# A change to a kernel

A Trainium2 kernel in raw Bass for eight cores. Each change is traced through the code before it is run; then its result is given, and at the end why.

## The inputs

From the reference program:

~~~python
kernel_name = 'mk_seq_postln_d1_jaxref_1024_683f3a'
def setup_inputs(seed: int = 0):
    np.random.seed(seed)
    _w = jnp.asarray
    def _L0_attn_setup():
        import jax, jax.numpy as jnp
        import numpy as np
        DIM = 1024
        NUM_HEADS = 16
        NUM_KV_HEADS = 2
        HEAD_DIM = DIM // NUM_HEADS
        REPEATS = NUM_HEADS // NUM_KV_HEADS
        WINDOW = 256
        HALF = WINDOW // 2
        BATCH, SEQ = (2, 2048)
        key = jax.random.key(seed)
        ks = jax.random.split(key, 9)
        sc = 1.0 / np.sqrt(DIM)
        return {'x': jax.random.normal(ks[0], (BATCH, SEQ, DIM), jnp.float32), 'Wq': jax.random.normal(ks[1], (DIM, NUM_HEADS * HEAD_DIM), jnp.float32) * sc, 'bq': jax.random.normal(ks[2], (NUM_HEADS * HEAD_DIM,), jnp.float32) * 0.01, 'Wk': jax.random.normal(ks[3], (DIM, NUM_KV_HEADS * HEAD_DIM), jnp.float32) * sc, 'bk': jax.random.normal(ks[4], (NUM_KV_HEADS * HEAD_DIM,), jnp.float32) * 0.01, 'Wv': jax.random.normal(ks[5], (DIM, NUM_KV_HEADS * HEAD_DIM), jnp.float32) * sc, 'bv': jax.random.normal(ks[6], (NUM_KV_HEADS * HEAD_DIM,), jnp.float32) * 0.01, 'Wo': jax.random.normal(ks[7], (DIM, DIM), jnp.float32) * sc, 'bo': jax.random.normal(ks[8], (DIM,), jnp.float32) * 0.01}
    _L0_attn_in = _L0_attn_setup()
    def _L0_ffn_setup():
        import jax, jax.numpy as jnp
        import numpy as np
        DIM = 1024
        def _reference_tuple_inner(x, W_r, W_k, W_v, mu_r, mu_k):
            B, T, C = x.shape
            x_prev = jnp.concatenate([jnp.zeros((B, 1, C), x.dtype), x[:, :-1, :]], axis=1)
            xr = mu_r * x + (1.0 - mu_r) * x_prev
            xk = mu_k * x + (1.0 - mu_k) * x_prev
            r = jax.nn.sigmoid(jnp.einsum('btc,dc->btd', xr, W_r))
            k = jnp.einsum('btc,dc->btd', xk, W_k)
            k_act = jnp.square(jax.nn.relu(k))
            out = r * jnp.einsum('btc,dc->btd', k_act, W_v)
            new_state = x[:, -1, :]
            return (out, new_state)
        key = jax.random.key(seed)
        ks = jax.random.split(key, 6)
        B, T, C = (8, 2048, DIM)
        x = jax.random.normal(ks[0], (B, T, C), dtype=jnp.float32)
        s = 1.0 / np.sqrt(C)
        W_r = jax.random.uniform(ks[1], (C, C), jnp.float32, -s, s)
        W_k = jax.random.uniform(ks[2], (C, C), jnp.float32, -s, s)
        W_v = jax.random.uniform(ks[3], (C, C), jnp.float32, -s, s)
        mu_r = jax.random.uniform(ks[4], (C,), jnp.float32)
        mu_k = jax.random.uniform(ks[5], (C,), jnp.float32)
        return {'x': x, 'W_r': W_r, 'W_k': W_k, 'W_v': W_v, 'mu_r': mu_r, 'mu_k': mu_k}
    _L0_ffn_in = _L0_ffn_setup()
    _d = {
        "L0_attn_x": _L0_attn_in["x"],
        "L0_attn_Wq": _L0_attn_in["Wq"],
        "L0_attn_bq": _L0_attn_in["bq"],
        "L0_attn_Wk": _L0_attn_in["Wk"],
        "L0_attn_bk": _L0_attn_in["bk"],
        "L0_attn_Wv": _L0_attn_in["Wv"],
        "L0_attn_bv": _L0_attn_in["bv"],
        "L0_attn_Wo": _L0_attn_in["Wo"],
        "L0_attn_bo": _L0_attn_in["bo"],
        "L0_ffn_W_r": _L0_ffn_in["W_r"],
        "L0_ffn_W_k": _L0_ffn_in["W_k"],
        "L0_ffn_W_v": _L0_ffn_in["W_v"],
        "L0_ffn_mu_r": _L0_ffn_in["mu_r"],
        "L0_ffn_mu_k": _L0_ffn_in["mu_k"],
    }
    _x0 = _d["L0_attn_x"]
    _d["L0_attn_x"] = jax.random.normal(jax.random.fold_in(jax.random.key(seed), 1), (4, 4096, 1024), dtype=_x0.dtype)
    del _x0
    return _d
~~~

## The kernel

This version passes the check below. Lines that stand in the diff are not repeated here, as marked.

~~~python
import numpy as np
import concourse.bass as bass
import concourse.mybir as mybir
from concourse.bass_utils import run_bass_kernel_spmd
from contextlib import ExitStack
F32 = mybir.dt.float32
BF16 = mybir.dt.bfloat16
AF = mybir.ActivationFunctionType
ALU = mybir.AluOpType
D = 1024
KC = 8
B_ = 4
# ... lines 13 to 29 stand in the diff
        slot_units[n].append(len(units))
        units.append(u)
# ... lines 32 to 50 stand in the diff
            put(n, ("k", h, u[1]) if u[0] == "k" else (u[0], 2 * h + u[1], u[2]))
    return units, slot_units
UNITS, SLOT = plan_units()
INDEX = {u: k for k, u in enumerate(UNITS)}
BY_ACT = "KVqkr"
ACT_COUNT, DVE_COUNT = [], []
for _u in UNITS:
    ACT_COUNT.append((ACT_COUNT[-1] if ACT_COUNT else 0) + (_u[0] in BY_ACT))
    DVE_COUNT.append((DVE_COUNT[-1] if DVE_COUNT else 0) + (_u[0] not in BY_ACT))
def build_nc():
    nc = bass.Bass("TRN2", target_bir_lowering=False)
    st = ExitStack()
    def dram(name, shape, kind="ExternalInput"):
        return nc.dram_tensor(name, shape, F32, kind=kind)
    def sb(name, shape, dt=BF16):
        return st.enter_context(nc.sbuf_tensor(name, shape, dt))
    def sem(name):
        return st.enter_context(nc.semaphore(name))
    xt_in = [dram("xt%d" % g, [4, 128, 2, XW[g]]) for g in range(5)]
    xres = dram("xres", [NT * 128, D])
    wq_in = dram("wq", [4, 128, KC, 256])
    wk_in = dram("wk", [128, KC, 128])
    wv_in = dram("wv", [128, KC, 128])
    wo_in = dram("wo", [KC, 128, D])
    wr_in = dram("wr", [KC, 128, D])
    wkf_in = dram("wkf", [KC, 128, D])
# ... lines 77 to 83 stand in the diff
    bufq = sb("bufq", [128, KC, D])
    w16k = sb("w16k", [128, KC, 128])
    w16v = sb("w16v", [128, KC, 128])
    w16o = sb("w16o", [128, KC, D])
    w16r = sb("w16r", [128, KC, D])
    w16kf = sb("w16kf", [128, KC, D])
# ... lines 90 to 115 stand in the diff
    psc = st.enter_context(nc.psum_tensor("psc", [128, 4, 512], F32))
# ... lines 117 to 122 stand in the diff
    th = [bufq[:, 4 + 2 * h:6 + 2 * h, :].bitcast(F32).rearrange("p a b -> p (a b)") for h in range(2)]
    bq_s, bk_s, bv_s = cols[:, 0:8], cols[:, 8:9], cols[:, 9:10]
    m_lo, m_hi = cols[:, 10:11], cols[:, 11:12]
    mur_s, muk_s = cols[:, 12:20], cols[:, 20:28]
    d_cols, d_mask, d_ident, d_bo = sem("d_cols"), sem("d_mask"), sem("d_ident"), sem("d_bo")
    d_wk, d_wv, d_wo = sem("d_wk"), sem("d_wv"), sem("d_wo")
    d_wr, d_wkf, d_wvf = sem("d_wr"), sem("d_wkf"), sem("d_wvf")
    d_wq = [sem("d_wq%d" % j) for j in range(4)]
# ... lines 131 to 164 stand in the diff
            bank = u % 3
            if u >= 3:
                if UNITS[u - 3][0] in BY_ACT:
                    e.wait_ge(s_ea, ACT_COUNT[u - 3])
                else:
                    e.wait_ge(s_ed, DVE_COUNT[u - 3])
            if kind in "KV":
                w, w_sem = (w16k, d_wk) if kind == "K" else (w16v, d_wv)
                if kind == "K":
                    e.wait_ge(d_xt[a], 64)
                if a == 0:
                    e.wait_ge(w_sem, 16)
                for kc in range(KC):
                    mm = e.matmul(pm[:, bank, 0:XW[a]], w[:, kc, :], xt[:, a % 2, kc, 0:XW[a]],
                                  start=(kc == 0), stop=(kc == KC - 1))
            elif kind == "q":
                if a == 0 and b % 2 == 0:
                    e.wait_ge(d_wq[b // 2], 16)
                for kc in range(KC):
                    mm = e.matmul(pm[:, bank, 0:QHI[a] - QLO[a]],
                                  bufq[:, kc, 128 * b:128 * b + 128],
                                  xt[:, a % 2, kc, QLO[a]:QHI[a]],
# ... lines 187 to 201 stand in the diff
                    e.wait_ge(s_mix, 8 * a + 8)
                if a == 0 and b == 0:
                    e.wait_ge(d_wkf, 128)
                for j in range(2):
                    dc = 2 * b + j
                    for kc in range(KC):
                        mm = e.matmul(pm[:, bank, 256 * j:256 * j + 256],
                                      w16kf[:, kc, 128 * dc:128 * dc + 128],
                                      xk[a % 2][:, kc, :],
                                      start=(kc == 0), stop=(kc == KC - 1))
            elif kind == "r":
                if a == 0 and b == 0:
                    e.wait_ge(d_wr, 128)
                for kc in range(KC):
                    mm = e.matmul(pm[:, bank, :],
                                  xr[(a // 2) % 2][:, kc, 128 * (a % 2):128 * (a % 2) + 128],
                                  w16r[:, kc, 512 * b:512 * b + 512],
                                  start=(kc == 0), stop=(kc == KC - 1))
            else:
                if a % 2 == 0 and b == 0:
                    e.wait_ge(s_ka, 4 * (a // 2) + 4)
                if a == 0 and b == 0:
                    e.wait_ge(d_wvf, 128)
                for kc in range(KC):
                    mm = e.matmul(pm[:, bank, :],
                                  kact[(a // 2) % 2][:, kc, 128 * (a % 2):128 * (a % 2) + 128],
# ... lines 228 to 248 stand in the diff
        e.wait_ge(d_mask, 16)
# ... lines 250 to 278 stand in the diff
            if kind not in BY_ACT:
                return
            src = pm[:, u % 3, :]
            e.wait_ge(s_mm, u + 1)
# ... lines 283 to 354 stand in the diff
                             bias=st1[:, tau % 2, 9:10]).then_inc(s_y, 1)
            for t in range(2):
                h, f = divmod(n - F0 - 10 - 2 * t, 12)
                if f == 0 and 0 <= h < NH:
                    r = 2 * h + t
# ... lines 360 to 366 stand in the diff
                if f == 0 and 0 <= h < NH:
                    r = 2 * h + t
                    e.wait_ge(s_ln2, r + 1)
                    e.activation(zb[:, r % 2, :], zb[:, r % 2, :], AF.Identity,
# ... lines 371 to 398 stand in the diff
                return
            src = pm[:, u % 3, :]
            e.wait_ge(s_mm, u + 1)
            if kind == "o":
                z = zx[:, a % 2, 512 * b:512 * b + 512]
                if b == 0:
                    e.wait_ge(d_xres[a % 2], 16 * (a // 2 + 1))
                    if a >= 2:
                        e.wait_ge(s_ln1, a - 1)
                e.scalar_tensor_tensor(z, src, 1.0, z, ALU.mult, ALU.add,
                                       accum_out=st1[:, a % 2, b:b + 1]).then_inc(s_ed, 1)
            else:
                e.wait_ge(s_ea, ACT_COUNT[INDEX[("r", a, b)]])
                if a >= 2 and b == 0:
                    e.wait_ge(d_out[a % 2], 16 * (a // 2))
                e.scalar_tensor_tensor(zb[:, a % 2, 512 * b:512 * b + 512],
                                       th[a % 2][:, 512 * b:512 * b + 512], 1.0, src,
                                       ALU.add, ALU.mult).then_inc(s_ed, 1)
                if b == 1:
                    if a >= 2:
                        e.wait_ge(s_ln2, a - 1)
                    e.wait_ge(s_ed, DVE_COUNT[u])
                    e.scalar_tensor_tensor(zb[:, a % 2, :], zb[:, a % 2, :], 0.5,
                                           qy[:, a + 1, :, :].rearrange("p a b -> p (a b)"),
                                           ALU.mult, ALU.add,
                                           accum_out=st2[:, a % 2, 0:1]).then_inc(s_z2, 1)
        def shift_diff(h):
            par = h % 2
            e.wait_ge(d_yT[par], 16 * (2 * (h // 2) + 2 + par))
            if h == 0:
                e.wait_ge(d_yT[1], 16)
                e.wait_ge(s_mm, INDEX[("q", 4, 7)] + 1)
            e.tensor_copy(yT[:, par, :, 15:16], yT[:, 1 - par, :, 271:272]).then_inc(s_pc, 1)
            if h >= 2:
                e.wait_ge(s_mm, INDEX[("r", 2 * (h - 2) + 1, 1)] + 1)
            e.wait_ge(s_pc, h + 1)
            e.tensor_tensor(xr[par][:, :, :], yT[:, par, :, 16:272], yT[:, par, :, 15:271],
                            ALU.subtract).then_inc(s_d, 1)
        def mix(h, c):
            par = h % 2
            if c == 0:
                e.wait_ge(s_d, h + 1)
            e.scalar_tensor_tensor(xk[par][:, c, :], xr[par][:, c, :], muk_s[:, c:c + 1],
# ... lines 442 to 460 stand in the diff
            if 0 <= h < NH and c < 8:
                if c == 0:
                    shift_diff(h)
                mix(h, c)
    def gpsimd(e):
        def x_piece(g, j):
            e.dma_start(xt[:, g % 2, 2 * j:2 * j + 2, 0:XW[g]], xt_in[g].ap()[j]).then_inc(d_xt[g], 16)
        def wq_piece(j):
            e.dma_start(bufq[:, :, 256 * j:256 * j + 256], wq_in.ap()[j]).then_inc(d_wq[j], 16)
        e.dma_start(w16k[:, :, :], wk_in.ap()).then_inc(d_wk, 16)
        for j in range(4):
            x_piece(0, j)
        wq_piece(0)
        e.dma_start(mask[:, :, :], mask_in.ap()).then_inc(d_mask, 16)
        e.dma_start(ident[:, :], ident_in.ap()).then_inc(d_ident, 16)
        e.wait_ge(d_xt[0], 64)
        wq_piece(1)
        e.wait_ge(d_wq[0], 16)
        e.dma_start(w16v[:, :, :], wv_in.ap()).then_inc(d_wv, 16)
        wq_piece(2)
        e.wait_ge(d_wq[1], 16)
        wq_piece(3)
        e.wait_ge(d_wq[2], 16)
        e.dma_start(bo16[:, :], bo_in.ap()).then_inc(d_bo, 16)
        def small(ins, s=s_p):
            nonlocal n_p
            n_p += 1
            ins.then_inc(s, 1)
            e.wait_ge(s_p, n_p)
        n_p = 0
        def layer_norm(stat, two, masked, done):
            total = stat[:, 0:1]
            if two:
                small(e.tensor_tensor(stat[:, 3:4], stat[:, 0:1], stat[:, 1:2], ALU.add))
                total = stat[:, 3:4]
            small(e.tensor_scalar(stat[:, 4:5], total, -1.0 / D, 0.0, ALU.mult, ALU.add))
            small(e.tensor_tensor(stat[:, 5:6], stat[:, 4:5], stat[:, 4:5], ALU.mult))
            small(e.tensor_scalar(stat[:, 6:7], stat[:, 2:3], 1.0 / D, 1e-5, ALU.mult, ALU.add))
            small(e.tensor_tensor(stat[:, 7:8], stat[:, 6:7], stat[:, 5:6], ALU.subtract))
            if masked:
                small(e.tensor_tensor(stat[:, 10:11], stat[:, 7:8], mhalf[:, :], ALU.pow))
                small(e.tensor_tensor(stat[:, 8:9], stat[:, 10:11], m_lo, ALU.mult))
            else:
                small(e.tensor_tensor(stat[:, 8:9], stat[:, 7:8], mhalf[:, :], ALU.pow))
# ... lines 505 to 519 stand in the diff
            if n < 4:
                x_piece(1, n)
            if 4 <= n < 12:
                e.dma_start(w16o[:, n - 4, :], wo_in.ap()[n - 4]).then_inc(d_wo, 16)
            if 12 <= n < 14:
                e.dma_start(zx[:, n - 12, :], xres.ap()[128 * (n - 12):128 * (n - 12) + 128, :]) \
                    .then_inc(d_xres[n - 12], 16)
            if 0 <= piece < 4:
                if piece == 0:
                    e.wait_ge(s_mm, INDEX[("q", 0, 7)] + 1)
                x_piece(2, piece)
            if 4 <= piece < 8:
                if piece == 4:
                    e.wait_ge(s_mm, INDEX[("q", 1, 7)] + 1)
                x_piece(3, piece - 4)
            if 8 <= piece < 16:
                e.dma_start(w16kf[:, piece - 8, :], wkf_in.ap()[piece - 8]).then_inc(d_wkf, 16)
            if 16 <= piece < 20:
                if piece == 16:
                    e.wait_ge(s_mm, INDEX[("q", 2, 7)] + 1)
                x_piece(4, piece - 16)
            if 20 <= piece < 28:
                e.dma_start(w16r[:, piece - 20, :], wr_in.ap()[piece - 20]).then_inc(d_wr, 16)
            if 28 <= piece < 36:
                e.dma_start(w16vf[:, piece - 28, :], wvf_in.ap()[piece - 28]).then_inc(d_wvf, 16)
            for t in range(2):
                h, f = divmod(n - F0 - 11 - 2 * t, 12)
                if f == 0 and 0 <= h < NH:
                    r = 2 * h + t
                    e.wait_ge(s_sq2, r + 1)
                    layer_norm(st2[:, r % 2, :], False, False, s_ln2)
    def sync(e):
# ... lines 552 to 569 stand in the diff
                e.wait_ge(d_yT[par], 16 * before)
# ... lines 571 to 581 stand in the diff
            h, f = divmod(n - F0 + 12, 12)
            if 0 <= h < NH and f in (0, 2):
                par = h % 2
                if h == 0 and f == 0:
                    y_transpose(0, 1, 128, 0)
                if f == 0 and h >= 1:
                    e.wait_ge(s_pc, h)
                y_transpose(2 * h + 1 + f // 2, par, 64 * f, 2 * (h // 2) + par + f // 2)
            for t in range(2):
                h, f = divmod(n - F0 - 13 - 2 * t, 12)
                if f == 0 and 0 <= h < NH:
                    r = 2 * h + t
                    e.wait_ge(s_o, r + 1)
                    if r >= 2:
                        e.wait_ge(d_out[r % 2], 16 * (r // 2))
                    e.dma_start(out.ap()[128 * r:128 * r + 128, :], zb[:, r % 2, :]) \
                        .then_inc(d_out[r % 2], 16)
        e.wait_ge(d_out[0], 16 * NH)
        e.wait_ge(d_out[1], 16 * NH)
    with nc.Block() as block:
        @block.sync
        def _(e):
            sync(e)
        @block.gpsimd
        def _(e):
            gpsimd(e)
        @block.tensor
        def _(e):
            tensor(e)
        @block.scalar
        def _(e):
            scalar(e)
        @block.vector
        def _(e):
            vector(e)
    st.close()
    nc.finalize()
    return nc
_NC_CACHE = None
def _get_nc():
    global _NC_CACHE
    if _NC_CACHE is None:
        _NC_CACHE = build_nc()
    return _NC_CACHE
def _by_chunks(w):
    return np.ascontiguousarray(w.reshape(KC, 128, w.shape[1]))
def _rows_first(w):
    n = w.shape[1]
    return np.ascontiguousarray(w.reshape(KC, 128, n).transpose(1, 0, 2))
def _host_inputs(L0_attn_x, L0_attn_Wq, L0_attn_bq, L0_attn_Wk, L0_attn_bk,
                 L0_attn_Wv, L0_attn_bv, L0_attn_Wo, L0_attn_bo,
                 L0_ffn_W_r, L0_ffn_W_k, L0_ffn_W_v, L0_ffn_mu_r, L0_ffn_mu_k):
    x = np.ascontiguousarray(np.asarray(L0_attn_x, dtype=np.float32))
# ... lines 635 to 642 stand in the diff
        wk=_rows_first(np.asarray(L0_attn_Wk, np.float32)),
        wv=_rows_first(np.asarray(L0_attn_Wv, np.float32)),
        wo=_by_chunks(np.asarray(L0_attn_Wo, np.float32)[order, :]),
        wr=_by_chunks(np.asarray(L0_ffn_W_r, np.float32).T),
        wkf=_by_chunks(np.asarray(L0_ffn_W_k, np.float32).T),
# ... lines 648 to 661 stand in the diff
        xT = np.ascontiguousarray(xp.T).reshape(KC, 128, XC).transpose(1, 0, 2)
        cols = np.zeros((128, 32), dtype=np.float32)
        cols[:, 0:8] = bq
        cols[:, 8] = np.asarray(L0_attn_bk, np.float32)
        cols[:, 9] = np.asarray(L0_attn_bv, np.float32)
        cols[:, 10] = 0.0 if h == 0 else 1.0
        cols[:, 11] = 1.0 if h == 0 else 0.0
        cols[:, 12:20] = np.asarray(L0_ffn_mu_r, np.float32).reshape(8, 128).T
        cols[:, 20:28] = np.asarray(L0_ffn_mu_k, np.float32).reshape(8, 128).T
        m = dict(shared)
# ... lines 672 to 678 stand in the diff
def kernel(**inputs):
    in_maps = _host_inputs(**inputs)
    nc = _get_nc()
    res = run_bass_kernel_spmd(nc, in_maps, core_ids=list(range(8)))
    full = np.empty((B_, S, D), dtype=np.float32)
    for core in range(8):
        b, h = divmod(core, 2)
        full[b, h * T:(h + 1) * T, :] = np.asarray(res.results[core]["out"])
    return full
~~~

## The check

Each version is built for the chip and then run in the instruction-level simulator with its race detector on. The run must end, and the outputs must be finite and agree with the reference within bounds. A version can fail by a data race, a semaphore race, a deadlock, NaN or inf, wrong values, a read of memory that it has not written, or a refusal by the build. The simulator fills memory that was never written with NaN and refuses most reads of bytes that still belong to an earlier tile.

## Change 1, to the kernel above

~~~diff
--- before.py
+++ after.py
@@ -13,17 +13,18 @@
 S = 4096
 T = 2048
 NT = 17
+NB = 33
 NKEY = 19
-XC = NKEY * 128
-NP = 8 * NT
+XC = 192 + T + 128
+NP = 4 * NB
 NH = 8
 F0 = 72
 NSLOT = F0 + 12 * NH + 6
 BIG = 1.0e30
-XW = (512, 512, 512, 512, 384)
+XW = (512, 512, 512, 512, 320)
 QLO = (128, 0, 0, 0, 0)
-QHI = (512, 512, 512, 512, 256)
-GSLOT = (None, 6, 22, 36, 50)
+QHI = (512, 512, 512, 512, 192)
+GSLOT = (None, 7, 22, 36, 50)
 def plan_units():
     units, slot_units = [], {n: [] for n in range(-1, NSLOT)}
     def put(n, u):
@@ -32,19 +33,19 @@
     put(-1, ("K", 0, 0))
     put(-1, ("q", 0, 0))
     put(-1, ("q", 0, 1))
-    todo = {n: [("q", 0, n + 2)] for n in range(6)}
-    todo[1].append(("V", 0, 0))
+    todo = {n: [("q", 0, 2 * n + 2), ("q", 0, 2 * n + 3)] for n in range(3)}
+    todo[3] = [("V", 0, 0)]
     for g in range(1, 5):
-        free = [n for n in range(GSLOT[g], NSLOT) if n < 14 or n % 8 not in (6, 7)]
+        free = [n for n in range(GSLOT[g], NSLOT) if n < 11 or n % 8 not in (3, 4)]
         us = [("K", g, 0), ("V", g, 0)] + [("q", g, dc) for dc in range(8)]
         todo.update({n: [u] for n, u in zip(free, us)})
     ffn = [("k", j) for j in range(4)] + [(a, t, nh) for a in "rv" for t in range(2) for nh in range(2)]
     for n in range(NSLOT):
-        s, i = divmod(n, 8)
         for u in todo.get(n, ()):
             put(n, u)
-        if 1 <= s <= NT and i in (6, 7):
-            put(n, ("o", s - 1, i - 6))
+        tau, i = divmod(n - 11, 8)
+        if 0 <= tau < NT and i in (0, 1):
+            put(n, ("o", tau, i))
         if 0 <= n - F0 < 12 * NH:
             h, f = divmod(n - F0, 12)
             u = ffn[f]
@@ -77,7 +78,7 @@
     wvf_in = dram("wvf", [KC, 128, D])
     cols_in = dram("cols", [128, 32])
     bo_in = dram("bo", [1, D])
-    mask_in = dram("mask", [128, 2, 128])
+    mask_in = dram("mask", [128, 2, 64])
     ident_in = dram("ident", [128, 128])
     out = dram("out", [T, D], "ExternalOutput")
     bufx = sb("bufx", [128, 2, KC, 512])
@@ -90,26 +91,25 @@
     w16vf = sb("w16vf", [128, KC, D])
     qy = sb("qy", [128, NT, 8, 128])
     k16 = sb("k16", [128, XC])
-    vt = sb("vt", [128, 512])
-    v16 = sb("v16", [128, NKEY, 128])
-    p16 = sb("p16", [128, 16, 384])
-    pt = sb("pt", [128, 8, 2, 3, 128])
+    vt = sb("vt", [128, 64 + XC + 64])
+    v16 = sb("v16", [128, 2, NKEY, 128])
+    p16 = sb("p16", [128, 2, 2, 2, 2, 320])
+    pt = sb("pt", [128, 2, 2, 2, 5, 128])
     ao = sb("ao", [128, 2, 8, 128])
     zx = sb("zx", [128, 2, D], F32)
     yT = sb("yT", [128, 2, KC, 272])
+    zb = sb("zb", [128, 2, D], F32)
     krelu = sb("krelu", [128, 2, 512])
-    zb = sb("zb", [128, 2, D], F32)
-    junk1 = sb("junk1", [128, D])
-    junk2 = sb("junk2", [128, D])
-    mask = sb("mask_s", [128, 2, 128])
+    junk = sb("junk", [128, D])
+    mask = sb("mask_s", [128, 2, 64])
     ident = sb("ident_s", [128, 128])
     bo16 = sb("bo16", [1, D])
-    ones1 = sb("ones1", [1, 128])
+    ones = sb("ones", [1, 128])
     cols = sb("cols_s", [128, 32], F32)
     bkm = sb("bkm", [128, 4], F32)
     nmax = sb("nmax", [128, 4, 2], F32)
-    sall = sb("sall", [128, 2, 16], F32)
-    rall = sb("rall", [128, 2, 16], F32)
+    sall = sb("sall", [128, 2, 8], F32)
+    rall = sb("rall", [128, 2, 8], F32)
     st1 = sb("st1", [128, 2, 12], F32)
     st2 = sb("st2", [128, 2, 12], F32)
     mhalf = sb("mhalf", [128, 1], F32)
@@ -117,6 +117,7 @@
     po = st.enter_context(nc.psum_tensor("po", [128, 512], F32))
     pm = st.enter_context(nc.psum_tensor("pm", [128, 3, 512], F32))
     xt = bufx
+    qb = qy[:, :, :, :].rearrange("p t a b -> p (t a b)").rearrange("p (s a b) -> p s a b", a=8, b=64)
     xr = [bufx[:, h, 0:4, :].rearrange("p a (b c) -> p (a b) c", c=256) for h in range(2)]
     xk = [bufx[:, h, 4:8, :].rearrange("p a (b c) -> p (a b) c", c=256) for h in range(2)]
     kact = [bufq[:, 2 * h:2 * h + 2, :].rearrange("p a (b c) -> p (a b) c", c=256) for h in range(2)]
@@ -131,34 +132,38 @@
     d_xt = [sem("d_xt%d" % g) for g in range(5)]
     d_xres = [sem("d_xres%d" % j) for j in range(2)]
     d_out = [sem("d_out%d" % j) for j in range(2)]
-    d_pt = [sem("d_pt%d" % j) for j in range(4)]
+    d_pt = [[sem("d_pt%d%d" % (r, j)) for j in range(2)] for r in range(2)]
     d_vt = sem("d_vt")
     d_yT = [sem("d_yT%d" % j) for j in range(2)]
     s_qk, s_mm, s_av = sem("s_qk"), sem("s_mm"), sem("s_av")
     s_cst, s_mx, s_rc, s_nm = sem("s_cst"), sem("s_mx"), sem("s_rc"), sem("s_nm")
     s_ed, s_z2, s_pc, s_d, s_mix = sem("s_ed"), sem("s_z2"), sem("s_pc"), sem("s_d"), sem("s_mix")
+    s_ka = sem("s_ka")
     s_ex, s_ea, s_ao, s_sq1 = sem("s_ex"), sem("s_ea"), sem("s_ao"), sem("s_sq1")
-    s_y, s_ka, s_sq2, s_o = sem("s_y"), sem("s_ka"), sem("s_sq2"), sem("s_o")
+    s_y, s_sq2, s_o = sem("s_y"), sem("s_sq2"), sem("s_o")
     s_p, s_ln1, s_ln2 = sem("s_p"), sem("s_ln1"), sem("s_ln2")
-    def key_group(tau):
-        return min((tau + 2) // 4, 4)
+    def key_group(b):
+        return min((64 * b + 319) // 512, 4)
+    def value_group(b):
+        return min((b // 2 + 2 + b % 2) // 4, 4)
     def tensor(e):
         def qk(n):
-            tau, i = divmod(n, 8)
-            if i == 0:
-                e.wait_ge(s_ea, ACT_COUNT[INDEX[("K", key_group(tau), 0)]])
-            if tau in (0, 3, 7, 11, 15):
-                e.wait_ge(s_ea, ACT_COUNT[INDEX[("q", (tau + 1) // 4, i)]])
+            b, j = divmod(n, 4)
+            if j == 0:
+                e.wait_ge(s_ea, ACT_COUNT[INDEX[("K", key_group(b), 0)]])
+            if b % 8 == 6 or b == 0:
+                e.wait_ge(s_ea, ACT_COUNT[INDEX[("q", (b + 2) // 8, 2 * j + 1)]])
             if n >= 2:
                 e.wait_ge(s_ex, n - 1)
             for g in range(2):
-                mm = e.matmul(psc[:, 2 * (n % 2) + g, 0:384],
-                              qy[64 * g:64 * g + 64, tau, i, :],
-                              k16[64 * g:64 * g + 64, 128 * tau:128 * tau + 384],
-                              start=True, stop=False)
+                e.matmul(psc[:, 2 * (n % 2) + g, 0:320],
+                         qb[64 * g:64 * g + 64, b + 1, 2 * j:2 * j + 2, :],
+                         k16[64 * g:64 * g + 64, 64 * b:64 * b + 320],
+                         start=True, stop=False)
             for g in range(2):
-                edges = psc[:, 2 * (n % 2) + g, 0:384].rearrange("p (c w) -> p c w", w=128)[:, 0:3:2, :]
-                mm = e.matmul(edges, ident[:, :], mask[:, :, :], start=False, stop=True)
+                edges = psc[:, 2 * (n % 2) + g, 0:320].rearrange("p (c w) -> p c w", w=64)[:, 0:5:4, :]
+                mm = e.matmul(edges, ident[64 * g:64 * g + 64, :], mask[64 * g:64 * g + 64, :, :],
+                              start=False, stop=True)
             mm.then_inc(s_qk, 1)
         def unit(u):
             kind, a, b = UNITS[u]
@@ -187,15 +192,16 @@
                                   start=(kc == 0), stop=(kc == KC - 1))
             elif kind == "o":
                 if b == 0:
-                    e.wait_ge(s_ao, 2 * a + 2)
+                    e.wait_ge(s_ao, 2 * a + 1)
+                if a == 0 and b == 0:
+                    e.wait_ge(s_cst, 1)
                 if a == 0 and b == 0:
                     e.wait_ge(d_wo, 128)
                     e.wait_ge(d_bo, 16)
-                    e.wait_ge(s_cst, 1)
                 for kc in range(KC):
                     e.matmul(pm[:, bank, :], ao[:, a % 2, kc, :], w16o[:, kc, 512 * b:512 * b + 512],
                              start=(kc == 0), stop=False)
-                mm = e.matmul(pm[:, bank, :], ones1[:, :], bo16[:, 512 * b:512 * b + 512],
+                mm = e.matmul(pm[:, bank, :], ones[:, :], bo16[:, 512 * b:512 * b + 512],
                               start=False, stop=True)
             elif kind == "k":
                 if b == 0:
@@ -228,21 +234,23 @@
                                   w16vf[:, kc, 512 * b:512 * b + 512],
                                   start=(kc == 0), stop=(kc == KC - 1))
             mm.then_inc(s_mm, 1)
-        def av(tau, half):
-            e.wait_ge(d_pt[2 * half], 16 * (tau + 1))
-            e.wait_ge(d_pt[2 * half + 1], 16 * (tau + 1))
-            if half == 0:
-                g_last = min((tau + 2) // 4, 4)
-                e.wait_ge(d_vt, 16 * (g_last + 1))
-            if 2 * tau + half >= 1:
-                e.wait_ge(s_ao, 2 * tau + half)
-            for c in range(3):
-                for g in range(2):
-                    mm = e.matmul(po[64 * g:64 * g + 64, :],
-                                  v16[:, tau + c, 64 * g:64 * g + 64],
-                                  pt[:, 4 * half:4 * half + 4, g, c, :],
-                                  start=(c == 0), stop=(c == 2),
-                                  tile_position=(0, 64 * g), skip_group_check=True)
+        def av(b):
+            r, k = b % 2, b // 2
+            e.wait_ge(d_pt[r][0], 16 * (k + 1))
+            e.wait_ge(d_pt[r][1], 16 * (k + 1))
+            e.wait_ge(d_vt, 32 * (value_group(b) + 1))
+            if b >= 1:
+                e.wait_ge(s_ao, b)
+            even = [(0, 128, 0, k + r), (0, 128, 1, k + r + 1), (0, 64, 2, k + r + 2)]
+            odd = [(64, 128, 2, k), (0, 128, 3, k + 1), (0, 128, 4, k + 2)]
+            for kind, parts in enumerate((even, odd)):
+                for m, (lo, hi, c, vc) in enumerate(parts):
+                    for g in range(2):
+                        mm = e.matmul(po[64 * g:64 * g + 64, 256 * kind:256 * kind + 256],
+                                      v16[lo:hi, (b + kind) % 2, vc, 64 * g:64 * g + 64],
+                                      pt[lo:hi, r, :, g, c, :],
+                                      start=(m == 0), stop=(m == 2),
+                                      tile_position=(lo, 64 * g), skip_group_check=True)
             mm.then_inc(s_av, 1)
         for u in SLOT[-1]:
             unit(u)
@@ -250,29 +258,29 @@
         e.wait_ge(d_ident, 16)
         qk(0)
         for n in range(NSLOT):
-            s, i = divmod(n, 8)
+            if n < 3:
+                for u in SLOT[n]:
+                    unit(u)
             if n + 1 < NP:
                 qk(n + 1)
-            for u in SLOT[n]:
-                unit(u)
-            if 1 <= s <= NT and i == 0:
-                av(s - 1, 0)
-            if 1 <= s <= NT and i == 4:
-                av(s - 1, 1)
+            if n >= 3:
+                for u in SLOT[n]:
+                    unit(u)
+            b, i = divmod(n - 8, 4)
+            if 0 <= b < NB and i == 0:
+                av(b)
     def scalar(e):
         e.add_instruction(mybir.InstLoadActFuncSet(
             name=nc.get_next_instruction_name(), act_func_set_id=0, ins=[], outs=[]))
-        def exp_pair(n):
-            tau, i = divmod(n, 8)
+        def exp_step(n):
+            b, j = divmod(n, 4)
             e.wait_ge(s_mx, n + 1)
-            if tau >= 1 and i % 2 == 0:
-                e.wait_ge(d_pt[i // 2], 16 * tau)
-            if tau >= 2 and i in (0, 4):
-                e.wait_ge(s_rc, 2 * (tau - 2) + i // 4 + 1)
+            if b >= 2 and j % 2 == 0:
+                e.wait_ge(d_pt[b % 2][j // 2], 16 * (b // 2))
             for g in range(2):
-                a = e.activation(p16[:, 2 * i + g, :], psc[:, 2 * (n % 2) + g, 0:384], AF.Exp,
+                a = e.activation(p16[:, b % 2, j // 2, g, j % 2, :], psc[:, 2 * (n % 2) + g, 0:320], AF.Exp,
                                  bias=nmax[:, n % 4, g:g + 1],
-                                 accum_out=sall[:, tau % 2, 2 * i + g:2 * i + g + 1])
+                                 accum_out=sall[:, b % 2, 2 * j + g:2 * j + g + 1])
             a.then_inc(s_ex, 1)
         def evac(u):
             kind, a, b = UNITS[u]
@@ -283,72 +291,75 @@
             if kind in "KV":
                 if a == 0 and kind == "K":
                     e.wait_ge(s_cst, 1)
-                if a >= 1 and kind == "V":
-                    e.wait_ge(d_vt, 16 * a)
-                dst = k16[:, 512 * a:512 * a + XW[a]] if kind == "K" else vt[:, 0:XW[a]]
+                if kind == "K":
+                    dst = k16[:, 512 * a:512 * a + XW[a]]
+                else:
+                    dst = vt[:, 64 + 512 * a:64 + 512 * a + XW[a]]
                 bias = bk_s if kind == "K" else bv_s
                 edge = bkm[:, 0:2] if kind == "K" else bkm[:, 2:4]
                 if a == 0:
-                    e.activation(dst[:, 0:256], src[:, 0:256], AF.Identity, bias=edge[:, 0:1])
-                    e.activation(dst[:, 256:512], src[:, 256:512], AF.Identity,
+                    e.activation(dst[:, 0:192], src[:, 0:192], AF.Identity, bias=edge[:, 0:1])
+                    e.activation(dst[:, 192:512], src[:, 192:512], AF.Identity,
                                  bias=bias).then_inc(s_ea, 1)
                 elif a == 4:
-                    e.activation(dst[:, 0:256], src[:, 0:256], AF.Identity, bias=bias)
-                    e.activation(dst[:, 256:384], src[:, 256:384], AF.Identity,
+                    e.activation(dst[:, 0:192], src[:, 0:192], AF.Identity, bias=bias)
+                    e.activation(dst[:, 192:320], src[:, 192:320], AF.Identity,
                                  bias=edge[:, 1:2]).then_inc(s_ea, 1)
                 else:
                     e.activation(dst, src, AF.Identity, bias=bias).then_inc(s_ea, 1)
             elif kind == "q":
                 w = QHI[a] - QLO[a]
-                t0 = (512 * a + QLO[a]) // 128 - 1
-                e.activation(qy[:, t0:t0 + w // 128, b, :],
-                             src[:, 0:w].rearrange("p (t c) -> p t c", c=128),
+                b0 = (512 * a + QLO[a] - 128) // 64
+                e.activation(qb[:, b0 + 1:b0 + 1 + w // 64, b, :],
+                             src[:, 0:w].rearrange("p (t c) -> p t c", c=64),
                              AF.Identity, bias=bq_s[:, b:b + 1]).then_inc(s_ea, 1)
             elif kind == "k":
-                e.activation(krelu[:, (4 * a + b) % 2, :], src, AF.Relu).then_inc(s_ea, 1)
+                if 4 * a + b >= 2:
+                    e.wait_ge(s_ka, 4 * a + b - 1)
+                e.activation(krelu[:, b % 2, :], src, AF.Relu).then_inc(s_ea, 1)
             else:
                 if a >= 2 and b == 0:
                     e.wait_ge(s_ed, DVE_COUNT[INDEX[("v", a - 2, 1)]])
                 e.activation(th[a % 2][:, 512 * b:512 * b + 512], src, AF.Tanh,
                              scale=0.5).then_inc(s_ea, 1)
-        def square(h, j):
-            e.wait_ge(s_ea, ACT_COUNT[INDEX[("k", h, j)]])
-            if h >= 2 and j == 0:
-                e.wait_ge(s_mm, INDEX[("v", 2 * (h - 2) + 1, 1)] + 1)
-            e.activation(kact[h % 2][:, 2 * j:2 * j + 2, :],
-                         krelu[:, (4 * h + j) % 2, :].rearrange("p (a b) -> p a b", b=256),
-                         AF.Square).then_inc(s_ka, 1)
-        def ao_out(tau, half):
-            e.wait_ge(s_av, 2 * tau + half + 1)
+        def ao_out(b):
+            tau, half = divmod(b + 1, 2)
+            e.wait_ge(s_av, b + 1)
             if tau >= 2 and half == 0:
                 e.wait_ge(s_mm, INDEX[("o", tau - 2, 1)] + 1)
-            e.activation(ao[:, tau % 2, 4 * half:4 * half + 4, :],
-                         po[:, :].rearrange("p (a b) -> p a b", b=128),
-                         AF.Copy).then_inc(s_ao, 1)
+            heads = ao[:, tau % 2, :, 64 * half:64 * half + 64] \
+                .rearrange("p (s k a) q -> p k s a q", k=2, a=2)
+            for kind in range(2):
+                a = e.activation(heads[:, kind, :, :, :],
+                                 po[:, 256 * kind:256 * kind + 256].rearrange("p (s a q) -> p s a q", a=2, q=64),
+                                 AF.Copy)
+            a.then_inc(s_ao, 1)
+        def sq1_before(n):
+            return max(0, min(NT, (n - 15) // 8 + 1))
+        def sq2_before(n):
+            return sum(1 for h in range(NH) for t in range(2) if F0 + 10 + 2 * t + 12 * h < n)
         for u in SLOT[-1]:
             evac(u)
         for n in range(NSLOT):
-            s, i = divmod(n, 8)
-            if 1 <= s <= NT and i == 1:
-                ao_out(s - 1, 0)
-            if 1 <= s <= NT and i == 5:
-                ao_out(s - 1, 1)
-            for u in SLOT[n - 1]:
-                if UNITS[u][0] == "k":
-                    square(UNITS[u][1], UNITS[u][2])
+            b, i = divmod(n - 9, 4)
+            if 0 <= b < NB and i == 0:
+                ao_out(b)
             if n < NP:
-                exp_pair(n)
+                exp_step(n)
             for u in SLOT[n]:
                 evac(u)
-            if 2 <= s < NT + 2 and i == 0:
-                tau = s - 2
+            tau, i = divmod(n - 14, 8)
+            if 0 <= tau < NT and i == 0:
                 e.wait_ge(s_ed, DVE_COUNT[INDEX[("o", tau, 1)]])
                 if tau >= 1:
-                    e.wait_ge(s_ln1, tau)
-                e.activation(junk1[:, :], zx[:, tau % 2, :], AF.Square,
+                    e.wait_ge(s_sq1, tau)
+                if sq2_before(n) >= 1:
+                    e.wait_ge(s_sq2, sq2_before(n))
+                if tau >= 2:
+                    e.wait_ge(s_ln1, tau - 1)
+                e.activation(junk[:, :], zx[:, tau % 2, :], AF.Square,
                              accum_out=st1[:, tau % 2, 2:3]).then_inc(s_sq1, 1)
-            if 2 <= s < NT + 2 and i == 2:
-                tau = s - 2
+            if 0 <= tau < NT and i == 2:
                 e.wait_ge(s_ln1, tau + 1)
                 e.activation(qy[:, tau, :, :].rearrange("p a b -> p (a b)"), zx[:, tau % 2, :],
                              AF.Identity, scale=st1[:, tau % 2, 8:9],
@@ -360,7 +371,9 @@
                     e.wait_ge(s_z2, r + 1)
                     if r >= 1:
                         e.wait_ge(s_ln2, r)
-                    e.activation(junk2[:, :], zb[:, r % 2, :], AF.Square,
+                    if sq1_before(n + 1) >= 1:
+                        e.wait_ge(s_sq1, sq1_before(n + 1))
+                    e.activation(junk[:, :], zb[:, r % 2, :], AF.Square,
                                  accum_out=st2[:, r % 2, 2:3]).then_inc(s_sq2, 1)
             for t in range(2):
                 h, f = divmod(n - F0 - 12 - 2 * t, 12)
@@ -371,28 +384,40 @@
                                  scale=st2[:, r % 2, 8:9],
                                  bias=st2[:, r % 2, 9:10]).then_inc(s_o, 1)
     def vector(e):
-        e.memset(ones1[:, :], 1.0)
+        e.memset(ones[:, :], 1.0)
+        e.memset(vt[:, 0:64], 0.0)
+        e.memset(vt[:, 64 + XC:128 + XC], 0.0)
+        e.memset(ao[:, 0, :, 0:64], 0.0)
         e.memset(mhalf[:, :], -0.5)
         e.wait_ge(d_cols, 16)
         e.tensor_tensor(bkm[:, 0:1], bk_s, m_lo, ALU.mult)
         e.tensor_tensor(bkm[:, 1:2], bk_s, m_hi, ALU.mult)
         e.tensor_tensor(bkm[:, 2:3], bv_s, m_lo, ALU.mult)
         e.tensor_tensor(bkm[:, 3:4], bv_s, m_hi, ALU.mult).then_inc(s_cst, 1)
-        def max_pair(n):
+        def max_step(n):
             e.wait_ge(s_qk, n + 1)
-            e.tensor_reduce(nmax[:, n % 4, :], psc[:, 2 * (n % 2):2 * (n % 2) + 2, 0:384],
+            e.tensor_reduce(nmax[:, n % 4, :], psc[:, 2 * (n % 2):2 * (n % 2) + 2, 0:320],
                             mybir.AxisListType.X, ALU.max, negate=True).then_inc(s_mx, 1)
-        def recip(tau, half):
-            e.wait_ge(s_ex, 8 * tau + 4 * half + 4)
-            e.reciprocal(rall[:, tau % 2, 8 * half:8 * half + 8],
-                         sall[:, tau % 2, 8 * half:8 * half + 8]).then_inc(s_rc, 1)
-        def norm(tau, quarter):
-            if quarter % 2 == 0:
-                e.wait_ge(s_rc, 2 * tau + quarter // 2 + 1)
-            for hh in range(4 * quarter, 4 * quarter + 4):
-                t = e.tensor_scalar(p16[:, hh, :], p16[:, hh, :], rall[:, tau % 2, hh:hh + 1],
-                                    None, ALU.mult)
+        def normalise(b, pair):
+            e.wait_ge(s_ex, 4 * b + 2 * pair + 2)
+            e.reciprocal(rall[:, b % 2, 4 * pair:4 * pair + 4],
+                         sall[:, b % 2, 4 * pair:4 * pair + 4]).then_inc(s_rc, 1)
+            e.wait_ge(s_rc, 2 * b + pair + 1)
+            for j in range(2):
+                for g in range(2):
+                    part = p16[:, b % 2, pair, g, j, :]
+                    r = 4 * pair + 2 * j + g
+                    t = e.tensor_scalar(part, part, rall[:, b % 2, r:r + 1], None, ALU.mult)
             t.then_inc(s_nm, 1)
+        def square(u):
+            kind, a, b = UNITS[u]
+            if kind != "k":
+                return
+            e.wait_ge(s_ea, ACT_COUNT[u])
+            if a >= 2 and b == 0:
+                e.wait_ge(s_mm, INDEX[("v", 2 * (a - 2) + 1, 1)] + 1)
+            half = krelu[:, b % 2, :].rearrange("p (a b) -> p a b", b=256)
+            e.tensor_tensor(kact[a % 2][:, 2 * b:2 * b + 2, :], half, half, ALU.mult).then_inc(s_ka, 1)
         def evac(u):
             kind, a, b = UNITS[u]
             if kind in BY_ACT:
@@ -442,19 +467,15 @@
                                    yT[:, par, c, 15:271], ALU.mult, ALU.add)
             e.scalar_tensor_tensor(xr[par][:, c, :], xr[par][:, c, :], mur_s[:, c:c + 1],
                                    yT[:, par, c, 15:271], ALU.mult, ALU.add).then_inc(s_mix, 1)
-        max_pair(0)
+        max_step(0)
         for n in range(NSLOT):
-            s, i = divmod(n, 8)
-            if 1 <= s <= NT and i == 0:
-                recip(s - 1, 1)
-            if s < NT and i == 4:
-                recip(s, 0)
             if n + 1 < NP:
-                max_pair(n + 1)
-            if 1 <= s <= NT and i in (0, 1):
-                norm(s - 1, 2 + i)
-            if s < NT and i in (4, 5):
-                norm(s, i - 4)
+                max_step(n + 1)
+            b, i = divmod(n - 2, 4)
+            if 0 <= b < NB and i in (0, 2):
+                normalise(b, i // 2)
+            for u in SLOT[n - 1]:
+                square(u)
             for u in SLOT[n]:
                 evac(u)
             h, c = divmod(n - F0 + 8, 12)
@@ -505,15 +526,14 @@
             e.tensor_tensor(stat[:, 9:10], stat[:, 4:5], stat[:, 8:9], ALU.mult).then_inc(done, 1)
         e.wait_ge(s_cst, 1)
         for n in range(NSLOT):
-            s, i = divmod(n, 8)
-            if 0 <= s - 2 < NT and i == 1:
-                tau = s - 2
+            tau, i = divmod(n - 15, 8)
+            if 0 <= tau < NT and i == 0:
                 e.wait_ge(s_sq1, tau + 1)
                 layer_norm(st1[:, tau % 2, :], True, tau == 0, s_ln1)
-            if 2 <= s < NT and i == 3:
-                e.wait_ge(s_y, s - 1)
-                e.dma_start(zx[:, s % 2, :], xres.ap()[128 * s:128 * s + 128, :]) \
-                    .then_inc(d_xres[s % 2], 16)
+            if 0 <= tau < NT - 2 and i == 2:
+                e.wait_ge(s_y, tau + 1)
+                e.dma_start(zx[:, tau % 2, :], xres.ap()[128 * (tau + 2):128 * (tau + 3), :]) \
+                    .then_inc(d_xres[tau % 2], 16)
             piece = 2 * ((n - 14) // 3) + (n - 14) % 3 if n >= 14 and (n - 14) % 3 < 2 else -1
             if 1 <= n < 14 or 0 <= piece < 36:
                 e.wait_ge(s_ex, n)
@@ -552,18 +572,24 @@
         e.dma_start(cols[:, :], cols_in.ap()).then_inc(d_cols, 16)
         def v_transpose(g):
             e.wait_ge(s_ea, ACT_COUNT[INDEX[("V", g, 0)]])
-            if g >= 1:
-                e.wait_ge(d_vt, 16 * g)
-            e.dma_start(v16[:, 4 * g:4 * g + XW[g] // 128, :], vt[:, 0:XW[g]],
-                        transpose=True).then_inc(d_vt, 16)
-        def p_transpose(tau, quarter):
-            e.wait_ge(s_nm, 4 * tau + quarter + 1)
-            if tau >= 1:
-                e.wait_ge(s_av, 2 * (tau - 1) + quarter // 2 + 1)
-                e.wait_ge(d_pt[quarter], 16 * tau)
-            e.dma_start(pt[:, 2 * quarter:2 * quarter + 2, :, :, :].rearrange("p a g c q -> p (a g c) q"),
-                        p16[:, 4 * quarter:4 * quarter + 4, :].rearrange("p a (c b) -> p (a c) b", b=128),
-                        transpose=True).then_inc(d_pt[quarter], 16)
+            if g == 0:
+                e.wait_ge(s_cst, 1)
+            else:
+                e.wait_ge(d_vt, 32 * g)
+            chunks = -(-XW[g] // 128)
+            for copy in range(2):
+                e.dma_start(v16[:, copy, 4 * g:4 * g + chunks, :],
+                            vt[:, 512 * g + 64 - 64 * copy:512 * g + 64 - 64 * copy + 128 * chunks],
+                            transpose=True).then_inc(d_vt, 16)
+        def p_transpose(b, pair):
+            r = b % 2
+            e.wait_ge(s_nm, 2 * b + pair + 1)
+            if b >= 2:
+                e.wait_ge(s_av, b - 1)
+                e.wait_ge(d_pt[r][pair], 16 * (b // 2))
+            e.dma_start(pt[:, r, pair, :, :, :].rearrange("p g c q -> p (g c) q"),
+                        p16[:, r, pair, :, :, :].rearrange("p g s w -> p (g s w)"),
+                        transpose=True).then_inc(d_pt[r][pair], 16)
         def y_transpose(tau, par, col, before):
             e.wait_ge(s_y, tau + 1)
             if before >= 1:
@@ -571,11 +597,9 @@
             e.dma_start(yT[:, par, :, 16 + col:144 + col], qy[:, tau, :, :],
                         transpose=True).then_inc(d_yT[par], 16)
         for n in range(NSLOT):
-            s, i = divmod(n, 8)
-            if 1 <= s <= NT and i in (0, 1):
-                p_transpose(s - 1, 2 + i)
-            if s < NT and i in (4, 5):
-                p_transpose(s, i - 4)
+            b, j = divmod(n - 2, 4)
+            if 0 <= b < NB and j in (0, 2):
+                p_transpose(b, j // 2)
             for u in SLOT[n - 1]:
                 if UNITS[u][0] == "V" and n >= 1:
                     v_transpose(UNITS[u][1])
@@ -635,8 +659,8 @@
     heads = np.array([h for i in range(8) for h in (i, 8 + i)])
     order = (heads[:, None] * 64 + np.arange(64)[None, :]).reshape(-1)
     wq = _rows_first(np.asarray(L0_attn_Wq, np.float32)[:, order])
-    r = np.arange(128)[:, None]
-    w = np.arange(128)[None, :]
+    r = np.arange(128)[:, None] % 64
+    w = np.arange(64)[None, :]
     mask = np.stack([np.where(w >= r, 0.0, -BIG), np.where(w < r, 0.0, -BIG)], 1).astype(np.float32)
     shared = dict(
         wq=np.ascontiguousarray(wq.reshape(128, KC, 4, 256).transpose(2, 0, 1, 3)),
@@ -648,14 +672,14 @@
         wvf=_by_chunks(np.asarray(L0_ffn_W_v, np.float32).T),
         bo=np.ascontiguousarray(np.asarray(L0_attn_bo, np.float32).reshape(1, D)),
         mask=mask,
-        ident=np.eye(128, dtype=np.float32),
+        ident=np.tile(np.eye(64, dtype=np.float32), (2, 2)),
     )
     bq = np.asarray(L0_attn_bq, np.float32)[order].reshape(8, 128).T
     in_maps = []
     for core in range(8):
         b, h = divmod(core, 2)
         t0 = h * T
-        lo = t0 - 256
+        lo = t0 - 192
         xp = np.zeros((XC, D), dtype=np.float32)
         s_lo, s_hi = max(lo, 0), min(lo + XC, S)
         xp[s_lo - lo:s_hi - lo, :] = x[b, s_lo:s_hi, :]
@@ -672,7 +696,7 @@
         for g in range(5):
             xg = xT[:, :, 512 * g:512 * g + XW[g]].reshape(128, 4, 2, XW[g])
             m["xt%d" % g] = np.ascontiguousarray(xg.transpose(1, 0, 2, 3))
-        m["xres"] = np.ascontiguousarray(xp[128:128 + NT * 128, :])
+        m["xres"] = np.ascontiguousarray(xp[64:64 + NT * 128, :])
         m["cols"] = cols
         in_maps.append(m)
     return in_maps
~~~

### Trace

1. The diff in order.
   - Constants: `NB = 33`, `XC = 2368`, `NP = 132`, group 4 narrowed to 320, new `QHI`, `GSLOT`. The unit plan moves "V 0", pairs "q 0", and puts "o" at slots 11+8*tau and 12+8*tau.
   - Buffers: `vt`, `v16` grow; `p16`, `pt`, `k16`, `mask`, `sall`, `rall` shrink; `junk1`/`junk2` merge into `junk`; `ones1` becomes `ones`; `qb` is a 64-query view of `qy`.
   - Semaphores: `d_pt` becomes 2x2 and `d_vt` counts 32 per group. `s_ka` is now incremented by the vector engine.
   - Tensor: `qk` works on 64-query blocks with 320 keys, the mask matmul has K=64, and `av` fills both halves of `po`.
   - Scalar: `exp_step`, edge widths, `ao_out` in two copies, waits for `junk`.
   - Vector: memsets for `vt` and `ao`, `normalise`, `square`.
   - Gpsimd: layer norm and residual slots move. Sync: two V transposes per group, one P transpose per pair.
   - Host: mask, identity, `lo`, `xres` offset.

2. Plan and geometry. 4*512+320 = 2368 = XC. Query block 0 starts at column 128, and block 32 ends at 128+33*64 = 2240 = 2048+192, which matches `QHI[4]`. The upper edge bias starts at 2048+192 = 2240, i.e. t0+2048. Output tile tau starts at column 64+128*tau, matching `xp[64:64 + NT * 128]`, and its end is 64+2176 = 2240. These agree.

3. Scores. For block b the keys are 64b to 64b+319. `key_group(32)` = 2367//512 = 4, `key_group(0)` = 0. The q waits fall at b = 0, 6, 14, 22, 30 for groups 0 to 4; group 0 supplies blocks 0 to 5 and group 1 supplies 6 to 13. Row p of `psc` is (head a, query q), and K=64 with the tiled identity delivers `mask[p % 64]`. Edge 0 keeps w >= r, edge 4 keeps w < r: the offset runs from -128 to below 128, as before. Does the second `start=False` matmul add properly? It touches the bank its own start matmul wrote, on the same row half. It adds.

4. V transposes. Copy 0 of chunk t holds positions 128t onward, copy 1 holds 128t-64 onward. Group 4 has 3 chunks: copy 0 reads `vt` 2112 to 2496, copy 1 reads 2048 to 2432. Valid data ends at 64+2368 = 2432 and `e.memset(vt[:, 64 + XC:128 + XC], 0.0)` covers 2432 to 2496. The head memset precedes `s_cst`, on which sync waits at g = 0. Both copies increment `d_vt`, but every wait asks for a multiple of 32, the total of everything issued. No partial count is used.

5. P transposes and `av`. Per g, 640 columns form 5 chunks: chunk 2 holds step 0 keys 256-319 on partitions 0-63 and step 1 keys 0-63 on 64-127. b=0: even uses copy 0 chunks 0,1,2; odd uses copy 1 chunk 0 partitions 64-127 (position 0), then chunks 1,2 (positions 64, 192). b=31 (k=15, r=1): even uses copy 1 chunks 16,17,18, from position 1984 = 64*31. b=32: last chunk is 18, within 19. `value_group(31)` = 18//4 = 4. Indices hold.

6. Row tiles in `av`. Even m=2 has `lo=0, hi=64`; the next is odd m=0 with `lo=64, hi=128`. Both write the one bank `po`, same quadrants, columns 0:256 and 256:512, at `tile_position` (0, 64g) and (64, 64g). Could they meet? The PSUM page of the Trainium skill says that two TensorE writes from different row tiles of one tiling mode into one bank and quadrant raise a collision, and no wait lies between them. This is a real hazard on the chip; whether the simulator's detector models it is not shown. It stays open as a possible B.

7. `p16` reuse: `exp_step` at b >= 2 waits `d_pt[b % 2][j // 2]` for 16*(b//2), thus for block b-2's transpose, which followed its normalise. `pt` reuse: sync waits `s_av` >= b-1, i.e. av(b-2). `po`: av(b) waits `s_ao` >= b. `psc`: qk(n) waits `s_ex` >= n-1. All close with a completion count.

8. `ao` and o. Block b goes to tile (b+1)//2; tile tau needs blocks through 2*tau, count 2*tau+1, which is the new wait. The untouched first half of tile 0 is zeroed before `s_cst`, and the first o waits for `s_cst`. `ao` slot reuse at half 0 waits for o of tau-2. y tile tau overwrites `qb` blocks of queries 2tau-1 and 2tau, already consumed through `s_ao`.

9. `junk`. `sq1_before(15)` = 1, counting slot 14 exactly; `sq2_before(n)` is strict, and the sq2 branch uses `sq1_before(n + 1)` because sq1 is issued earlier in that slot. Every counted instruction precedes in program order, so no cycle. `krelu` reuse waits for square i-2, issued by the vector engine one slot after that unit; acyclic too.

10. SBUF space, in bytes per partition. The net change is k16 -128, vt +3968, v16 +4864, p16 -2048, pt -2048, junk -2048, mask -256, sall and rall -128: +2176. The total is near the limit, so it is added up.
    - bufx, bufq, w16o, w16r, w16kf, w16vf: 6*16384 = 98304. w16k, w16v: 4096, giving 102400.
    - qy 34816: 137216. k16 4736: 141952. vt 4992: 146944. v16 9728: 156672.
    - p16 10240, pt 10240: 177152. ao 4096, zx 8192: 189440. yT 8704, zb 8192: 206336.
    - krelu 2048, junk 2048: 210432. mask 256, ident 256: 210944. bo16 2048, ones 256: 213248.
    - cols 128, bkm 16, nmax 32, sall 64, rall 64, st1 96, st2 96, mhalf 4: 213748.

11. The limit. The SBUF page of the Trainium skill gives 224 KiB active less 16 KiB of descriptor scratch, 229376-16384 = 212992. The old total is 213748-2176 = 211572, which fits by 1420 bytes. The new one is 756 bytes above. Could something be shared? `sb` enters every tensor in one `ExitStack` closed only at the end, so all are live together, and the one-partition `bo16` and `ones` still take their bytes on every partition. Even uncounted padding only adds. The gpsimd queue issues casting DMAs, so the scratch is needed.

12. Weighing. The index arithmetic, waits and unit order hold. Met first is allocation: 213748 bytes against 212992, certain on every schedule if the reserve is the full 16 KiB. Behind it stands the row-tile meeting in `po`. The forecast is a build refusal for lack of SBUF space; the narrow margin leaves some doubt.

Verdict before the run: the build refuses it (chance of passing: 24 in 100).

### Result

The version was refused by the build.

~~~text
AssertionError: ran out of SBUF while allocating tensor bo16 (dt.bfloat16[1, 1024]); need 2048B, have 1888B (base=227456, top=229344)
  line 705, in kernel: nc = _get_nc()
  line 648, in _get_nc: _NC_CACHE = build_nc()
  line 106, in build_nc: bo16 = sb("bo16", [1, D])
  line 67, in sb: return st.enter_context(nc.sbuf_tensor(name, shape, dt))
~~~

## Trying a fix

Steps 10 and 11 found this fault. The message stops at `bo16`, which needs 2048 bytes with 1888 left, and 756 more bytes are due behind it. A repair must free over 916 bytes plus padding. Step 11 overlooked time sharing inside one tensor: `krelu` fits exactly in `w16k`, whose last reader precedes the feed-forward units.

~~~diff
--- before.py
+++ after.py
@@ -100,5 +100,4 @@
     yT = sb("yT", [128, 2, KC, 272])
     zb = sb("zb", [128, 2, D], F32)
-    krelu = sb("krelu", [128, 2, 512])
     junk = sb("junk", [128, D])
     mask = sb("mask_s", [128, 2, 64])
@@ -118,4 +117,5 @@
     pm = st.enter_context(nc.psum_tensor("pm", [128, 3, 512], F32))
     xt = bufx
+    krelu = w16k[:, :, :].rearrange("p a b -> p (a b)").rearrange("p (j w) -> p j w", w=512)
     qb = qy[:, :, :, :].rearrange("p t a b -> p (t a b)").rearrange("p (s a b) -> p s a b", a=8, b=64)
     xr = [bufx[:, h, 0:4, :].rearrange("p a (b c) -> p (a b) c", c=256) for h in range(2)]
~~~

The view frees 2048 bytes, so the base at `bo16` becomes 225408 and the remainder ends near 228256, below 229344. Unit K 4 runs at slot 50 and the first k unit no earlier than slot 72; its Relu waits for `s_mm` at `u + 1`, which covers every K matmul. Nothing reloads `w16k`. The main risk is a second fault hidden by the build refusal, chiefly the row tiles that meet in `po`. Chance of passing: 71 in 100.

The patched version failed with a data race.

~~~text
PsumBankConflict: PSUM bank conflict (core 0): PE WRITE(po) and the earlier PE WRITE(po) both use PSUM bank 4, partitions 0-31, and nothing orders them: the earlier instruction is PE instruction #141 and engine PE is only synchronized with PE instructions through #112. PSUM collision: two Tensor Engine matmuls from different row tiles (stationary operands at SBUF partitions 0 and 64, tiling mode 64x64) write the same PSUM bank quadrant (partitions 0-63 and 0-63) without ordering. The PE array runs different row tiles of one tiling mode concurrently; on trn2 this is NRT error 1004 (PSUM_COLLISION) at 4 or more fp32 columns per matmul and silently wrong sums at 1-2 columns. Order the two with a semaphore wait, or put them on different banks. (neuron-cc's scheduler fences such pairs, in a pass concourse does not run; Tile serializes the accesses to each PSUM bank.)
[cut]
~~~

### A second try, on top of the first

The first try's cause was right: the build now succeeds, and the fault it hid shows. It is the meeting in step 6. In `av`, the third even part has stationary rows `v16[0:64]` and the first odd part has `v16[64:128]`. Both write `po`, bank 4, in the same quadrants, at row tiles 0 and 64. The change's two lists issue them one after another, and no wait stands between; the message finds PE synchronized with PE only through #112, before its #141. The rest of the message is cut. Separate column halves do not help, since the conflict goes by bank and quadrant. All eight PSUM banks are taken, so in this order of the parts the even half is made to finish before the odd half starts, here by a semaphore. Between blocks the `s_ao` wait already orders them, and `qk` keeps each row tile in its own banks.

~~~diff
--- before.py
+++ after.py
@@ -140,4 +140,5 @@
     s_ed, s_z2, s_pc, s_d, s_mix = sem("s_ed"), sem("s_z2"), sem("s_pc"), sem("s_d"), sem("s_mix")
     s_ka = sem("s_ka")
+    s_half = sem("s_half")
     s_ex, s_ea, s_ao, s_sq1 = sem("s_ex"), sem("s_ea"), sem("s_ao"), sem("s_sq1")
     s_y, s_sq2, s_o = sem("s_y"), sem("s_sq2"), sem("s_o")
@@ -252,4 +253,7 @@
                                       start=(m == 0), stop=(m == 2),
                                       tile_position=(lo, 64 * g), skip_group_check=True)
+                if kind == 0:
+                    mm.then_inc(s_half, 1)
+                    e.wait_ge(s_half, b + 1)
             mm.then_inc(s_av, 1)
         for u in SLOT[-1]:
~~~

The sixth even matmul raises `s_half` to b+1 on completion, matmuls complete in order, and the odd half is issued only after that wait. `s_av` keeps one count per block, so its other waits stay right. Each increment follows the previous wait on the same engine, and nothing else is needed to satisfy it, so no deadlock arises. The remaining risk is another fault in the part of the run, or of the message, that was not shown. Chance of passing: 77 in 100.

The patched version passed the check.

The run confirms that the half-way wait removes the bank conflict and that `krelu` over `w16k` raises no race or wrong value; the patched version was not run on a chip. The patch cures both faults. It gives up overlap between the even and odd halves of `av`: the tensor engine issues nothing while the even half finishes.

## Why change 1 failed

The SBUF rule is that tensors live together must fit, in bytes per partition, under the top after the reserve. The tensors declared before `bo16` sum to 210944, so 16512 bytes of the base lie outside them: the 16384 of descriptor scratch that the SBUF page of the Trainium skill gives, and 128 more. The top is 32 below 229376. The kernel's own tensors thus have 212832 bytes, and the change raises their sum from 211572 to 213748. Before it, the smaller `vt` and `v16` left room for `krelu` and `bo16`.

The second fault is the one that step 6 left open: two matmuls from different row tiles of one tiling mode may not write one bank and quadrant without a wait or an explicit drain between them. The kernel before the change was safe in `po` because each `av` matmul took all 128 rows of `v16` and `pt`, so it used no such pair of row tiles.

On a chip. The build refuses this version, so no program exists and nothing reaches a chip.

The trace in hindsight. The forecast was right. Steps 10 and 11 decided it: the byte sum 213748 recounts, and the prefix 210944 fits the reported base.

Step 11 is false in its limit: "229376-16384 = 212992" should be 212832 by the message. So "fits by 1420 bytes" is 1260 and "756 bytes above" is 916, before any padding. Step 12 repeats 212992. Step 4 is false where it says that every wait on `d_vt` asks for the total of everything issued: `av(1)` waits for 32 while the transposes of group 1 may already be in flight. The wait is still safe, because `v_transpose(g)` issues those transposes only after `d_vt` has reached `32 * g`, so they cannot fill the count that `av(1)` waits for. Step 11 also answers "Could something be shared?" too soon: allocations live to the end, but the data in `w16k` is dead before `krelu` is first written.

The result settles step 12's "if the reserve is the full 16 KiB": the reserve is at least that. Step 6's row-tile doubt in `po` was hidden by the refusal. The first try's run shows that the simulator does report the pair, so step 12's claim that the waits hold is false there. The patched version passed with a wait between the halves.

To carry over. When a change enlarges or duplicates buffers in a kernel near the SBUF limit, add every live tensor in bytes per partition and compare with 224 KiB less the 16 KiB scratch and less small reserves such as the 160 bytes seen here. When it splits a matmul into row tiles, put a semaphore wait between matmuls from different row tiles of one tiling mode that write one PSUM bank and quadrant, or give them different banks.
